# Layer 0 feature step regrouped over PSUM banks, its node bias added early, and the later layers' weights loaded up front

A Trainium2 kernel in Tile, reviewed for correctness before it was run.

## The reference

~~~python
import numpy as np
import jax
import jax.numpy as jnp
def _softmax(x, axis=-1):
    return jax.nn.softmax(x, axis=axis)
def _gelu(x):
    return jax.nn.gelu(x, approximate=True)
def _silu(x):
    return jax.nn.silu(x)
def _sigmoid(x):
    return jax.nn.sigmoid(x)
def _layernorm(x, axis=-1, eps=1e-5):
    m = jnp.mean(x, axis=axis, keepdims=True)
    v = jnp.var(x, axis=axis, keepdims=True)
    return (x - m) / jnp.sqrt(v + eps)
def _scatter_add(tgt, idx, src, axis=0):
    return tgt.at[idx].add(src)
def _segment_sum(src, seg, n):
    return jax.ops.segment_sum(src, seg, n)
kernel_name = 'mk_adj_resnorm_d4_adj_64_a9a1d7'
def setup_inputs(seed: int = 0):
    np.random.seed(seed)
    _w = jnp.asarray
    def _rec_inputs():
        import jax
        import jax.numpy as jnp
        _gk = jax.random.key(seed)
        x = -0.0002928 + 1 * jax.random.normal(jax.random.fold_in(_gk, 1), (8, 2048, 64), jnp.float32)
        _w = (1.0 + jnp.arange(2048, dtype=jnp.float32)) ** -0.5
        _w = _w / _w.mean()
        _pij = jnp.clip(0.00195312 * _w[:, None] * _w[None, :], 0.0, 1.0)
        _a = jax.random.uniform(jax.random.fold_in(_gk, 2), (2048, 2048)) < _pij
        _a = jnp.logical_or(_a, jnp.swapaxes(_a, -1, -2))
        _a = jnp.logical_or(_a, jnp.eye(2048, dtype=bool))
        _af = _a.astype(jnp.float32)
        _af = _af / jnp.maximum(_af.sum(-1, keepdims=True), 1.0)
        adj = _af
        return x, adj
    x, adj = _rec_inputs()
    def _L0_gnn_setup():
        import jax, jax.numpy as jnp
        import numpy as np
        key = jax.random.key(seed)
        ks = jax.random.split(key, 5)
        B, N, IN, OUT, K, D = (32, 2048, 64, 64, 3, 16)
        x = jax.random.normal(ks[0], (B, N, IN), dtype=jnp.float32)
        A = jax.random.uniform(ks[1], (N, N), dtype=jnp.float32)
        A = A / jnp.sum(A, axis=-1, keepdims=True)
        embedding = jax.random.normal(ks[2], (N, D), dtype=jnp.float32) * 0.3
        weight = jax.random.normal(ks[3], (D, K, IN, OUT), dtype=jnp.float32) * 0.1
        bias = jax.random.normal(ks[4], (D, OUT), dtype=jnp.float32) * 0.1
        return {'x': x, 'A': A, 'embedding': embedding, 'weight': weight, 'bias': bias}
    _L0_gnn_all = _L0_gnn_setup()
    _L0_gnn_in = {k: v for k, v in _L0_gnn_all.items() if k in ('embedding', 'weight', 'bias', )}
    del _L0_gnn_all
    def _L1_gnn_setup():
        import jax, jax.numpy as jnp
        import numpy as np
        B, N, F, L = (4, 8192, 64, 2)
        key = jax.random.key(seed)
        k1, k2, k3 = jax.random.split(key, 3)
        x = jax.random.normal(k1, (B, N, F), dtype=jnp.float32)
        net_params = jax.random.normal(k2, (L * F * F,), dtype=jnp.float32)
        A = jax.random.normal(k3, (N, N), dtype=jnp.float32)
        return {'x': x, 't': 0, 'net_params': net_params, 'A': A}
    _L1_gnn_all = _L1_gnn_setup()
    _L1_gnn_in = {k: v for k, v in _L1_gnn_all.items() if k in ('net_params', )}
    del _L1_gnn_all
    def _L2_gnn_setup():
        import jax, jax.numpy as jnp
        import numpy as np
        B, N, F_IN, F_OUT = (65536, 17, 64, 64)
        key = jax.random.key(seed)
        k1, k2, k3, k4 = jax.random.split(key, 4)
        x = jax.random.normal(k1, (B, N, F_IN), dtype=jnp.float32)
        adj = jax.random.uniform(k2, (N, N), dtype=jnp.float32)
        adj = (adj + adj.T) * 0.5
        weight_self = jax.random.normal(k3, (F_IN, F_OUT), dtype=jnp.float32) * (1.0 / np.sqrt(F_IN))
        weight_neighbor = jax.random.normal(k4, (F_IN, F_OUT), dtype=jnp.float32) * (1.0 / np.sqrt(F_IN))
        bias = jnp.zeros((F_OUT,), dtype=jnp.float32)
        return {'x': x, 'adj': adj, 'weight_self': weight_self, 'weight_neighbor': weight_neighbor, 'bias': bias}
    _L2_gnn_all = _L2_gnn_setup()
    _L2_gnn_in = {k: v for k, v in _L2_gnn_all.items() if k in ('weight_self', 'weight_neighbor', 'bias', )}
    del _L2_gnn_all
    def _L3_gnn_setup():
        import jax, jax.numpy as jnp
        import numpy as np
        B, N, IN_SIZE, K, OUT = (32, 2048, 64, 2, 64)
        NUM_MATRICES = 2 * K + 1
        key = jax.random.key(seed)
        k1, k2, k3, k4 = jax.random.split(key, 4)
        inputs_and_state = jax.random.normal(k1, (B, N, IN_SIZE), dtype=jnp.float32)
        support0 = jax.random.uniform(k2, (N, N), dtype=jnp.float32) / N
        support1 = jax.random.uniform(k3, (N, N), dtype=jnp.float32) / N
        fan_in, fan_out = (IN_SIZE * NUM_MATRICES, OUT)
        std = 1.414 * np.sqrt(2.0 / (fan_in + fan_out))
        weight = jax.random.normal(k4, (fan_in, fan_out), dtype=jnp.float32) * std
        bias = jnp.zeros((OUT,), dtype=jnp.float32)
        return {'inputs_and_state': inputs_and_state, 'support0': support0, 'support1': support1, 'weight': weight, 'bias': bias}
    _L3_gnn_all = _L3_gnn_setup()
    _L3_gnn_in = {k: v for k, v in _L3_gnn_all.items() if k in ('weight', 'bias', )}
    del _L3_gnn_all
    return {
        "x": x,
        "adj": adj,
        "L0_gnn_embedding": _L0_gnn_in["embedding"],
        "L0_gnn_weight": _L0_gnn_in["weight"],
        "L0_gnn_bias": _L0_gnn_in["bias"],
        "L1_gnn_net_params": _L1_gnn_in["net_params"],
        "L2_gnn_weight_self": _L2_gnn_in["weight_self"],
        "L2_gnn_weight_neighbor": _L2_gnn_in["weight_neighbor"],
        "L2_gnn_bias": _L2_gnn_in["bias"],
        "L3_gnn_weight": _L3_gnn_in["weight"],
        "L3_gnn_bias": _L3_gnn_in["bias"],
    }
def reference(x, adj, L0_gnn_embedding, L0_gnn_weight, L0_gnn_bias, L1_gnn_net_params, L2_gnn_weight_self, L2_gnn_weight_neighbor, L2_gnn_bias, L3_gnn_weight, L3_gnn_bias):
    import jax
    import jax.numpy as jnp
    def _L0_gnn_ref(x, A, embedding, weight, bias):
        import jax, jax.numpy as jnp
        import numpy as np
        K = weight.shape[1]
        N = A.shape[-2]
        w = jnp.einsum('nd,dkio->nkio', embedding, weight)
        b = jnp.einsum('nd,do->no', embedding, bias)
        As = [jnp.eye(N, dtype=x.dtype)]
        if K > 1:
            As.append(A)
        for _ in range(2, K):
            As.append(2.0 * (A @ As[-1]) - As[-2])
        A_stack = jnp.stack(As, 0)
        x_g = jnp.einsum('knm,bmc->bnkc', A_stack, x)
        out = jnp.einsum('bnki,nkio->bno', x_g, w)
        return out + b
    def _L1_gnn_ref(x, t, net_params, A):
        import jax, jax.numpy as jnp
        import numpy as np
        B, N, F, L = (4, 8192, 64, 2)
        weights = net_params.reshape(L, F, F)
        z = x.reshape(-1, A.shape[1], F)
        for i in range(L):
            h = jnp.einsum('mn,bnf->bmf', A, z)
            z = jnp.einsum('bmf,fg->bmg', h, weights[i])
            z = jax.nn.relu(z)
        return z
    def _L2_gnn_ref(x, adj, weight_self, weight_neighbor, bias):
        import jax, jax.numpy as jnp
        import numpy as np
        B, N, F_IN, F_OUT = (65536, 17, 64, 64)
        out_self = jnp.einsum('bni,io->bno', x, weight_self)
        x_neighbors = jnp.einsum('nm,bmi->bni', adj, x)
        out_neighbors = jnp.einsum('bni,io->bno', x_neighbors, weight_neighbor)
        return out_self + out_neighbors + bias
    def _L3_gnn_ref(inputs_and_state, support0, support1, weight, bias):
        import jax, jax.numpy as jnp
        import numpy as np
        B, N, IN_SIZE, K, OUT = (32, 2048, 64, 2, 64)
        NUM_MATRICES = 2 * K + 1
        x0 = inputs_and_state
        x_stack = [x0]
        for support in (support0, support1):
            x1 = jnp.einsum('ij,bjk->bik', support, x0)
            x_stack.append(x1)
            x_prev, x_curr = (x0, x1)
            for _ in range(2, K + 1):
                x2 = 2.0 * jnp.einsum('ij,bjk->bik', support, x_curr) - x_prev
                x_stack.append(x2)
                x_prev, x_curr = (x_curr, x2)
        x_cat = jnp.concatenate(x_stack, axis=-1)
        out = jnp.einsum('bnf,fo->bno', x_cat, weight) + bias
        return out
    x = _layernorm(x + _L0_gnn_ref(x, adj, L0_gnn_embedding, L0_gnn_weight, L0_gnn_bias), axis=-1)
    x = _layernorm(x + _L1_gnn_ref(x, 0, L1_gnn_net_params, adj), axis=-1)
    x = _layernorm(x + _L2_gnn_ref(x, adj, L2_gnn_weight_self, L2_gnn_weight_neighbor, L2_gnn_bias), axis=-1)
    x = _layernorm(x + _L3_gnn_ref(x, adj, adj, L3_gnn_weight, L3_gnn_bias), axis=-1)
    return x
_drawn_inputs = setup_inputs
def setup_inputs(seed=0):
    import zlib
    import numpy as np
    out = dict(_drawn_inputs(seed))
    spreads = {'L2_gnn_bias': (0.0, 0.1), 'L3_gnn_bias': (0.0, 0.1)}
    factors = {}
    for name, (base, spread) in spreads.items():
        noise = np.random.default_rng([zlib.crc32(name.encode()), seed]).standard_normal(out[name].shape)
        drawn = base * np.exp(spread * noise) if base else spread * noise
        out[name] = jnp.asarray(drawn.astype(out[name].dtype))
    for name, factor in factors.items():
        out[name] = (out[name] * factor).astype(out[name].dtype)
    return out
~~~

## The kernel before

This version passed the check below.

~~~python
from contextlib import ExitStack
import concourse.bass as bass
import concourse.tile as tile
from concourse import mybir
from concourse.bass import ts
from concourse.masks import make_identity
from concourse._compat import with_exitstack
F32 = mybir.dt.float32
AF = mybir.ActivationFunctionType
ALU = mybir.AluOpType
AX = mybir.AxisListType
PSUM = bass.MemoryType.PSUM
DRAM = bass.MemoryType.DRAM
P = 128
EPS = 1e-5
GW = 512
TG = GW // P
A11, A12, A22, S1, S2, S3, S4 = range(7)
class Pump:
    def __init__(self):
        self.jobs = []
        self.rate = 1
        self.gate = None
        self.owed = 0
    def add(self, gen):
        self.jobs.append(gen)
    def mark(self):
        self.gate = self.jobs[-1] if self.jobs else None
    def pass_mark(self):
        while self.gate in self.jobs:
            self.step(1)
    def step(self, n=1):
        self.owed += n
        n, self.owed = int(self.owed), self.owed - int(self.owed)
        while n > 0 and self.jobs:
            try:
                next(self.jobs[0])
                n -= 1
            except StopIteration:
                self.jobs.pop(0)
    def drain(self):
        while self.jobs:
            self.step(1)
@with_exitstack
def kernel_body(
    ctx: ExitStack,
    tc: tile.TileContext,
    x: bass.AP,
    xT: bass.AP,
    blocks: bass.AP,
    emb: bass.AP,
    w_l0: bass.AP,
    b_l0: bass.AP,
    w_l1: bass.AP,
    w_self: bass.AP,
    w_neigh: bass.AP,
    b_l2: bass.AP,
    w_l3: bass.AP,
    b_l3: bass.AP,
    out: bass.AP,
):
    nc = tc.nc
    N, BF = x.shape
    D = emb.shape[1]
    F = b_l0.shape[1]
    B = BF // F
    NT = N // P
    NG = N // GW
    NP = B // 2
    DH = D // 2
    BLK = TG * GW
    big = ctx.enter_context(tc.tile_pool(name="big", bufs=1))
    const = ctx.enter_context(tc.tile_pool(name="const", bufs=1))
    small = ctx.enter_context(tc.tile_pool(name="small", bufs=1))
    ring = ctx.enter_context(tc.tile_pool(name="ring", bufs=4))
    ring2 = None
    sums = ctx.enter_context(tc.tile_pool(name="sums", bufs=1))
    dram = ctx.enter_context(tc.tile_pool(name="dram", bufs=1, space=DRAM))
    t1T = dram.tile([NP, P, N], F32, tag="t1T", name="t1T")
    pump = Pump()
    first = ExitStack()
    xy = big.tile([P, NT, 2, BF], F32, tag="xy", name="xy")
    x_v = x.rearrange("(t p) c -> p t c", p=P)
    out_v = out.rearrange("(t p) c -> p t c", p=P)
    comb = [dram.tile([8, P, BLK], F32, tag=f"comb{q}", name=f"comb{q}") for q in range(7)]
    def slice_chunk(ns, j):
        a = ring.tile([P, NG, TG * P], F32, tag="a", name="a")
        nc.sync.dma_start(a, blocks[:, j, :, ns].rearrange("i p m n -> p i (m n)"))
        return a
    chunks = {}
    for j in range(NG):
        chunks[0, j] = slice_chunk(0, j)
        tq = slice(j * TG, (j + 1) * TG)
        nc.scalar.dma_start(xy[:, tq, 0, :], x_v[:, tq, :])
    ident = const.tile([P, P], F32, tag="ident", name="ident")
    make_identity(nc, ident)
    def xcol(slot, t, p):
        return xy[:, t, slot, ts(p, 2 * F)]
    loads = 0
    def load(q, s):
        nonlocal loads
        loads += 1
        a = (ring if ring2 is None or loads % 3 else ring2).tile([P, TG, TG, P], F32, tag="a", name="a")
        if q in (A11, A12, A22) and s < 4:
            i, j = {A11: (0, 0), A12: (0, 2), A22: (2, 2)}[q]
            nc.sync.dma_start(a, blocks[i + s // 2, j + s % 2])
        else:
            nc.sync.dma_start(a, comb[q][s].rearrange("p (n m c) -> p n m c", n=TG, m=TG))
        return a
    def product(src, feature, between=None, rate=1):
        def quarter(h, c):
            return xy[:, h * NT // 2 : (h + 1) * NT // 2, src, c * 4 * F : (c + 1) * 4 * F]
        def add(out, a, b, op=ALU.add):
            nc.vector.tensor_tensor(out, a, b, op)
            return out
        def new_t():
            return sums.tile([P, NT // 2, 4 * F], F32, tag="T", name="T", bufs=3)
        def new_c():
            return sums.tile([P, 4, GW], F32, tag="C", name="C", bufs=4)
        def inner(q, b, finish):
            b11, b12, b21, b22 = (
                b[:, hm * TG : (hm + 1) * TG, ts(hc, 2 * F)] for hm in range(2) for hc in range(2)
            )
            def new():
                return sums.tile([P, TG, 2 * F], F32, tag="t", name="t", bufs=5)
            t1 = add(new(), b12, b11, ALU.subtract)
            t2 = add(new(), b22, t1, ALU.subtract)
            t3 = add(new(), b22, b12, ALU.subtract)
            t4 = add(new(), b21, t2, ALU.subtract)
            def mul(ps, s, xb, start, stop=True):
                a = load(q, s)
                for m in range(TG):
                    nc.tensor.matmul(
                        ps, xb[:, m, :], a[:, :, m, :], start=(start and m == 0),
                        stop=(m == TG - 1), skip_group_check=True,
                    )
                pump.step(pump.rate)
            def bank(n):
                return p_mm.tile([P, GW], F32, tag="mm", name=f"mm{n}")
            pa, pb = bank("a"), bank("b")
            mul(pa, 0, b11, True)
            p1 = sums.tile([P, GW], F32, tag="p1", name="p1")
            nc.scalar.copy(p1, pa)
            mul(pb, 5, t2, True)
            u2 = add(sums.tile([P, GW], F32, tag="u2", name="u2"), pb, p1)
            mul(pa, 1, b21, False)
            finish(0, pa, None)
            mul(pb, 6, t3, False)
            u3 = add(sums.tile([P, GW], F32, tag="u3", name="u3"), pb, p1)
            pc = bank("c")
            mul(pc, 4, t1, True)
            finish(3, pc, u3)
            mul(pb, 3, t4, False)
            finish(2, pb, p1)
            mul(pc, 7, b22, False)
            finish(1, pc, u2)
        def fresh(c):
            def finish(blk, ps, plus):
                if plus is None:
                    nc.scalar.copy(c[:, blk, :], ps)
                else:
                    add(c[:, blk, :], ps, plus)
            return finish
        def onto(c, base):
            def finish(blk, ps, plus):
                if plus is None:
                    add(c[:, blk, :], ps, base[:, blk, :])
                else:
                    tmp = sums.tile([P, GW], F32, tag="tmp", name="tmp", bufs=2)
                    add(tmp, ps, plus)
                    add(c[:, blk, :], tmp, base[:, blk, :])
            return finish
        def hand_over(c, ih, ch):
            for blk in range(4):
                pump.add(feature(2 * ih + blk // 2, 2 * ch + blk % 2, c[:, blk, :]))
        b11, b12, b21, b22 = (quarter(h, c) for h in range(2) for c in range(2))
        pump.pass_mark()
        u, v = new_c(), new_c()
        inner(A11, b11, fresh(u))
        t1 = add(new_t(), b12, b11, ALU.subtract)
        inner(S1, t1, fresh(v))
        pump.drain()
        pump.rate = rate
        if between is not None:
            between()
        t2 = add(new_t(), b22, t1, ALU.subtract)
        c = new_c()
        inner(A12, b21, onto(c, u))
        hand_over(c, 0, 0)
        inner(S2, t2, onto(u, u))
        c = new_c()
        add(c, u, v)
        inner(S4, b22, onto(c, c))
        hand_over(c, 0, 1)
        pump.mark()
        t3 = add(new_t(), b22, b12, ALU.subtract)
        add(t2, b21, t2, ALU.subtract)
        inner(S3, t3, onto(u, u))
        add(v, v, u)
        hand_over(v, 1, 1)
        inner(A22, t2, onto(u, u))
        hand_over(u, 1, 0)
    def to_nodes(dst, pool, tiles, p, hT):
        pt = pool.tile([P, TG, P], F32, tag="pt", name="pt_n")
        for k in range(TG):
            nc.tensor.transpose(pt[:, k, :], hT[:, ts(k, P)], ident)
        nc.scalar.copy(xy[:, tiles, dst, ts(p, 2 * F)], pt)
    def layernorm(i, c, slot, bias=None, store=False):
        cols = slice(c * BF // 2, (c + 1) * BF // 2)
        tiles = slice(i * TG, (i + 1) * TG)
        shape = [P, TG, B // 2, F]
        v = xy[:, tiles, slot, cols].rearrange("p t (b f) -> p t b f", f=F)
        if bias is not None:
            nc.vector.tensor_tensor(v, v, bias.to_broadcast(shape), ALU.add)
        sm = small.tile(shape[:3], F32, tag="sm", name="sm", bufs=2)
        nc.vector.tensor_reduce(sm, v, AX.X, ALU.add)
        nc.vector.scalar_tensor_tensor(
            v, sm.unsqueeze(3).to_broadcast(shape), -1.0 / F, v, ALU.mult, ALU.add
        )
        sq = small.tile(shape, F32, tag="sq", name="sq")
        nc.scalar.activation(sq, v, AF.Square)
        yield
        ss = small.tile(shape[:3], F32, tag="ss", name="ss")
        nc.vector.tensor_reduce(ss, sq, AX.X, ALU.add)
        nc.vector.tensor_scalar(ss, ss, 1.0 / F, EPS, ALU.mult, ALU.add)
        rs = small.tile(shape[:3], F32, tag="rs", name="rs")
        nc.vector.reciprocal(rs, ss)
        nc.scalar.activation(rs, rs, AF.Sqrt)
        nw = small.tile(shape[:3], F32, tag="nw", name="nw")
        nc.vector.tensor_tensor(nw, rs, rs, ALU.mult)
        nc.vector.scalar_tensor_tensor(nw, nw, -0.5, ss, ALU.mult, ALU.mult)
        nc.vector.scalar_tensor_tensor(rs, nw, 1.5, rs, ALU.add, ALU.mult)
        nc.vector.tensor_tensor(v, v, rs.unsqueeze(3).to_broadcast(shape), ALU.mult)
        if store:
            nc.sync.dma_start(out_v[:, tiles, cols], xy[:, tiles, slot, cols])
        yield
    def then(feature, finish):
        seen = set()
        def both(i, p, hT):
            yield from feature(i, p, hT)
            seen.add((i, p))
            if (i, p ^ 1) in seen:
                yield from finish(i, p // 2)
        return both
    if True:
        l0 = first.enter_context(tc.tile_pool(name="l0", bufs=1))
        wn = l0.tile([P, 3, D, F], F32, tag="wn", name="wn")
        for k in range(2):
            half = slice(k * F, (k + 1) * F)
            for n in range(3):
                nc.gpsimd.dma_start(wn[half, n], w_l0[:, n].rearrange("d i o -> i d o"))
        e_sb = l0.tile([P, NT, D], F32, tag="e_sb", name="e_sb")
        nc.gpsimd.dma_start(e_sb, emb.rearrange("(t p) d -> p t d", p=P))
        bias0 = l0.tile([D, F], F32, tag="bias0", name="bias0")
        nc.gpsimd.dma_start(bias0, b_l0)
        nc.vector.tensor_tensor(wn[:, 0], wn[:, 0], wn[:, 2], ALU.subtract)
        nc.vector.tensor_scalar(wn[:, 2], wn[:, 2], 2.0, None, ALU.mult)
        def prepare(ns, ch):
            def add(out, a, b, op=ALU.add):
                nc.vector.tensor_tensor(out, a, b, op)
            def keep(q, s0, src):
                dst = comb[q][s0 : s0 + 4].rearrange("s p (n c) -> p s n c", n=TG)
                nc.gpsimd.dma_start(dst[:, :, ns], src)
            def inner(q, q00, q01, q10, q11):
                s = sums.tile([P, 4, GW], F32, tag="C", name="si", bufs=4)
                add(s[:, 0], q10, q11)
                add(s[:, 1], s[:, 0], q00, ALU.subtract)
                add(s[:, 2], q00, q10, ALU.subtract)
                add(s[:, 3], q01, s[:, 1], ALU.subtract)
                keep(q, 4, s)
            def raw(I, J):
                return [ch[2 * J + b][:, 2 * I + a] for a in range(2) for b in range(2)]
            def outer(a, b, op):
                s = sums.tile([P, 2, 2, GW], F32, tag="T", name="so", bufs=3)
                for c in range(2):
                    add(s[:, :, c], a(c), b(c), op)
                return s
            def rq(I, J):
                return lambda c: ch[2 * J + c][:, 2 * I : 2 * I + 2]
            def sq(s):
                return lambda c: s[:, :, c]
            def put(q, s):
                flat = s.rearrange("p a b c -> p (a b) c")
                keep(q, 0, flat)
                inner(q, *(flat[:, k] for k in range(4)))
            inner(A11, *raw(0, 0))
            inner(A12, *raw(0, 1))
            inner(A22, *raw(1, 1))
            s1 = outer(rq(1, 0), rq(1, 1), ALU.add)
            put(S1, s1)
            s2 = outer(sq(s1), rq(0, 0), ALU.subtract)
            put(S2, s2)
            s4 = outer(rq(0, 1), sq(s2), ALU.subtract)
            put(S4, s4)
            s3 = outer(rq(0, 0), rq(1, 0), ALU.subtract)
            put(S3, s3)
        with tc.tile_pool(name="p_n", bufs=4, space=PSUM) as p_n, tc.tile_pool(
            name="p_tn", bufs=2, space=PSUM
        ) as p_tn:
            for ns in range(TG):
                tiles = slice(ns, NT, TG)
                ps = [p_n.tile([P, GW], F32, tag="mm", name="ps_n") for p in range(NP)]
                ch = [chunks.pop((ns, j)) for j in range(NG)]
                prepare(ns, ch)
                for j in range(NG):
                    for p in range(NP):
                        for m in range(TG):
                            nc.tensor.matmul(
                                ps[p],
                                xcol(0, TG * j + m, p),
                                ch[j][:, :, ts(m, P)],
                                start=(j == 0 and m == 0),
                                stop=(j == NG - 1 and m == TG - 1),
                            )
                        pump.step()
                for p in range(NP):
                    hT = sums.tile([P, GW], F32, tag="tmp", name="hT", bufs=2)
                    nc.scalar.copy(hT, ps[p])
                    nc.sync.dma_start(
                        t1T[p].rearrange("f (i n c) -> f i n c", i=NG, n=TG)[:, :, ns],
                        hT.rearrange("f (i c) -> f i c", i=NG),
                    )
                    def back(p=p, hT=hT, tiles=tiles):
                        to_nodes(1, p_tn, tiles, p, hT)
                        yield
                    pump.add(back())
                if ns + 1 < TG:
                    for j in range(NG):
                        chunks[ns + 1, j] = slice_chunk(ns + 1, j)
            pump.drain()
        p_mm = ctx.enter_context(tc.tile_pool(name="p_mm", bufs=3, space=PSUM))
        if True:
            p_y = first.enter_context(tc.tile_pool(name="p_y", bufs=2, space=PSUM))
            p_t = first.enter_context(tc.tile_pool(name="p_t", bufs=1, space=PSUM))
            order = [
                (2 * ih + k // 2, 2 * ch + k % 2)
                for ih, ch in ((0, 0), (0, 1), (1, 1), (1, 0)) for k in range(4)
            ]
            fetched = {}
            def fetch(k):
                if k < len(order):
                    i, p = order[k]
                    fetched[i, p] = [l0.tile([P, GW], F32, tag=n, name=n, bufs=2) for n in ("xT", "tT")]
                    for tile_, src in zip(fetched[i, p], (xT, t1T)):
                        nc.sync.dma_start(tile_, src[p][:, ts(i, GW)])
            def feature0(g, p, hT):
                if (g, p) == order[0]:
                    fetch(0)
                fetch(order.index((g, p)) + 1)
                terms = fetched.pop((g, p)) + [hT]
                for k in range(TG):
                    t = g * TG + k
                    acc = xy[:, t, 0, ts(p, 2 * F)].rearrange("p (b f) -> p b f", f=F)
                    s = l0.tile([P, DH, 2, F], F32, tag="s", name="s", bufs=2)
                    for h in range(2):
                        dh = slice(h * DH, (h + 1) * DH)
                        y = p_y.tile([P, 2, DH * F], F32, tag="y", name="y")
                        for n in range(3):
                            for b in range(2):
                                half = slice(b * F, (b + 1) * F)
                                nc.tensor.matmul(
                                    y[:, b, :], terms[n][half, ts(k, P)], wn[half, n, dh, :],
                                    start=(n == 0), stop=(n == 2),
                                )
                        for d in range(DH):
                            e = e_sb[:, t, h * DH + d : h * DH + d + 1]
                            if d % 2:
                                nc.scalar.activation(
                                    s[:, h * DH // 2 + d // 2], y[:, :, ts(d, F)], AF.Copy, scale=e
                                )
                            else:
                                nc.vector.scalar_tensor_tensor(
                                    acc, y[:, :, ts(d, F)], e, acc, ALU.mult, ALU.add
                                )
                    n = DH // 2
                    while n:
                        nc.gpsimd.tensor_tensor(s[:, :n], s[:, :n], s[:, n : 2 * n], ALU.add)
                        n //= 2
                    nc.gpsimd.tensor_tensor(acc, acc, s[:, 0], ALU.add)
                    yield
            def finish0(i, c):
                pe = p_t.tile([P, TG, P], F32, tag="pt", name="pe")
                for k in range(TG):
                    nc.tensor.transpose(pe[:D, k, :], e_sb[:, i * TG + k, :], ident)
                eT = sums.tile([D, TG, P], F32, tag="tmp", name="eT", bufs=2)
                nc.scalar.copy(eT, pe[:D])
                pb = p_t.tile([P, TG, F], F32, tag="pt", name="pb")
                for k in range(TG):
                    nc.tensor.matmul(pb[:, k, :], eT[:, k, :], bias0, start=True, stop=True)
                yield from layernorm(i, c, 0, pb.unsqueeze(2))
            product(1, then(feature0, finish0), rate=1.5)
    W1A, W1B, W2N, W2S, W3X, W3A, W3AA = range(7)
    wd = w3 = b2 = b3 = late = p_z = None
    def to_late():
        nonlocal wd, w3, b2, b3, late, p_t, p_z, ring2
        first.close()
        late = ctx.enter_context(tc.tile_pool(name="late", bufs=1))
        ring2 = ctx.enter_context(tc.tile_pool(name="ring2", bufs=2))
        p_t = ctx.enter_context(tc.tile_pool(name="p_t2", bufs=2, space=PSUM))
        p_z = ctx.enter_context(tc.tile_pool(name="p_z", bufs=2, space=PSUM))
        wd = late.tile([P, 7, P], F32, tag="wd", name="wd")
        w3 = late.tile([P, 5, F], F32, tag="w3", name="w3")
        nc.gpsimd.memset(wd, 0.0)
        for k in range(2):
            half = slice(k * F, (k + 1) * F)
            for i, src in ((W1A, w_l1[0]), (W1B, w_l1[1]), (W2N, w_neigh), (W2S, w_self)):
                nc.gpsimd.dma_start(wd[half, i, half], src)
            nc.gpsimd.dma_start(w3[half], w_l3.rearrange("(k i) o -> i k o", i=F))
        b2 = late.tile([P, F], F32, tag="b2", name="b2")
        nc.gpsimd.dma_start(b2, b_l2.to_broadcast([P, F]))
        b3 = late.tile([P, F], F32, tag="b3", name="b3")
        nc.gpsimd.dma_start(b3, b_l3.to_broadcast([P, F]))
        for k in range(2):
            half = slice(k * F, (k + 1) * F)
            nc.vector.tensor_tensor(wd[half, W3A, half], w3[half, 1], w3[half, 3], ALU.add)
            nc.vector.tensor_tensor(w3[half, 2], w3[half, 2], w3[half, 4], ALU.add)
            nc.vector.tensor_tensor(wd[half, W3X, half], w3[half, 0], w3[half, 2], ALU.subtract)
            nc.vector.tensor_scalar(wd[half, W3AA, half], w3[half, 2], 2.0, None, ALU.mult)
    def pair_transposed(g, p, slot):
        pt = p_t.tile([P, GW], F32, tag="pt", name="pt2")
        for k in range(TG):
            nc.tensor.transpose(pt[:, ts(k, P)], xy[:, g * TG + k, slot, ts(p, 2 * F)], ident)
        xT = late.tile([P, GW], F32, tag=f"xT{slot}", name=f"xT{slot}")
        nc.scalar.copy(xT, pt)
        return xT
    def project(terms):
        z = p_z.tile([P, TG, P], F32, tag="z", name="z")
        for k in range(TG):
            for n, (aT, w) in enumerate(terms):
                nc.tensor.matmul(
                    z[:, k, :], aT[:, ts(k, P)], wd[:, w, :],
                    start=(n == 0), stop=(n == len(terms) - 1),
                )
        return z
    def row(b):
        return b.unsqueeze(1).unsqueeze(1)
    def part(g, p, slot):
        return xy[:, g * TG : (g + 1) * TG, slot, ts(p, 2 * F)]
    def feature1a(g, p, hT):
        nc.scalar.activation(part(g, p, 1), project([(hT, W1A)]), AF.Relu)
        yield
    def feature1b(g, p, hT):
        z = project([(hT, W1B)])
        nc.vector.scalar_tensor_tensor(part(g, p, 0), z, 0.0, part(g, p, 0), ALU.max, ALU.add)
        yield
    product(0, feature1a, to_late)
    product(1, then(feature1b, lambda i, c: layernorm(i, c, 0)))
    def feature2(g, p, hT):
        z = project([(pair_transposed(g, p, 0), W2S), (hT, W2N)])
        nc.vector.tensor_tensor(part(g, p, 1), z, part(g, p, 0), ALU.add)
        yield
    product(0, then(feature2, lambda i, c: layernorm(i, c, 1, row(b2))))
    def feature3a(g, p, hT):
        to_nodes(0, p_t, slice(g * TG, (g + 1) * TG), p, hT)
        yield
    def feature3(g, p, hT):
        x0 = pair_transposed(g, p, 1)
        x1 = pair_transposed(g, p, 0)
        yield
        z = project([(x0, W3X), (x1, W3A), (hT, W3AA)])
        nc.vector.tensor_tensor(part(g, p, 1), z, part(g, p, 1), ALU.add)
        yield
    product(1, feature3a)
    product(0, then(feature3, lambda i, c: layernorm(i, c, 1, row(b3), store=True)))
    pump.drain()
def kernel(
    x, adj, L0_gnn_embedding, L0_gnn_weight, L0_gnn_bias, L1_gnn_net_params,
    L2_gnn_weight_self, L2_gnn_weight_neighbor, L2_gnn_bias, L3_gnn_weight, L3_gnn_bias,
):
    import numpy as np
    import concourse.bacc as bacc
    from concourse.bass_utils import run_bass_kernel_spmd
    x = np.asarray(x)
    B, N, F = x.shape
    cut = np.asarray(adj).reshape(4, 4, 128, 4, 4, 128)
    layout = [
        ("x", x.transpose(1, 0, 2).reshape(N, B * F)),
        ("xT", x.transpose(0, 2, 1).reshape(B // 2, 2 * F, N)),
        ("blocks", cut.transpose(0, 3, 5, 1, 4, 2)),
        ("emb", np.asarray(L0_gnn_embedding)),
        ("w_l0", np.asarray(L0_gnn_weight)),
        ("b_l0", np.asarray(L0_gnn_bias)),
        ("w_l1", np.asarray(L1_gnn_net_params).reshape(2, F, F)),
        ("w_self", np.asarray(L2_gnn_weight_self)),
        ("w_neigh", np.asarray(L2_gnn_weight_neighbor)),
        ("b_l2", np.asarray(L2_gnn_bias).reshape(1, F)),
        ("w_l3", np.asarray(L3_gnn_weight)),
        ("b_l3", np.asarray(L3_gnn_bias).reshape(1, F)),
    ]
    nc = bacc.Bacc("TRN2", target_bir_lowering=False, num_devices=1)
    arrays, args = {}, []
    for name, a in layout:
        a = np.ascontiguousarray(a)
        arrays[f"in_{name}"] = a
        args.append(
            nc.dram_tensor(f"in_{name}", a.shape, mybir.dt.from_np(a.dtype), kind="ExternalInput").ap()
        )
    args.append(nc.dram_tensor("out", (N, B * F), F32, kind="ExternalOutput").ap())
    with tile.TileContext(nc) as tc:
        kernel_body(tc, *args)
    r = run_bass_kernel_spmd(nc, [arrays], core_ids=[0])
    o = np.asarray(r.results[0]["out"])
    return np.ascontiguousarray(o.reshape(N, B, F).transpose(1, 0, 2))
~~~

## The change

The change shortens the layer 0 feature step. Each half of the depth dimension is split into two PSUM tiles, `y0` for VectorE and `y1` for ScalarE, so the two engines drain different banks while consecutive matmuls alternate between row halves. The node bias is now computed once at the start from a host-transposed embedding `embT` and added to `xy` slot 0 during the last slice of the first product. The weights of the later layers are loaded and summed during the first product, so `to_late` only opens pools.

~~~diff
--- before.py
+++ after.py
@@ -48,8 +48,9 @@
     x: bass.AP,
     xT: bass.AP,
     blocks: bass.AP,
     emb: bass.AP,
+    embT: bass.AP,
     w_l0: bass.AP,
     b_l0: bass.AP,
     w_l1: bass.AP,
     w_self: bass.AP,
@@ -66,9 +67,9 @@
     B = BF // F
     NT = N // P
     NG = N // GW
     NP = B // 2
-    DH = D // 2
+    DQ = D // 4
     BLK = TG * GW
     big = ctx.enter_context(tc.tile_pool(name="big", bufs=1))
     const = ctx.enter_context(tc.tile_pool(name="const", bufs=1))
     small = ctx.enter_context(tc.tile_pool(name="small", bufs=1))
@@ -93,8 +94,12 @@
         tq = slice(j * TG, (j + 1) * TG)
         nc.scalar.dma_start(xy[:, tq, 0, :], x_v[:, tq, :])
     ident = const.tile([P, P], F32, tag="ident", name="ident")
     make_identity(nc, ident)
+    W1A, W1B, W2N, W2S, W3X, W3A, W3AA = range(7)
+    wd = const.tile([P, 7, P], F32, tag="wd", name="wd")
+    b2 = const.tile([P, F], F32, tag="b2", name="b2")
+    b3 = const.tile([P, F], F32, tag="b3", name="b3")
     def xcol(slot, t, p):
         return xy[:, t, slot, ts(p, 2 * F)]
     loads = 0
     def load(q, s):
@@ -243,19 +248,35 @@
                 yield from finish(i, p // 2)
         return both
     if True:
         l0 = first.enter_context(tc.tile_pool(name="l0", bufs=1))
-        wn = l0.tile([P, 3, D, F], F32, tag="wn", name="wn")
-        for k in range(2):
-            half = slice(k * F, (k + 1) * F)
-            for n in range(3):
-                nc.gpsimd.dma_start(wn[half, n], w_l0[:, n].rearrange("d i o -> i d o"))
         e_sb = l0.tile([P, NT, D], F32, tag="e_sb", name="e_sb")
         nc.gpsimd.dma_start(e_sb, emb.rearrange("(t p) d -> p t d", p=P))
-        bias0 = l0.tile([D, F], F32, tag="bias0", name="bias0")
-        nc.gpsimd.dma_start(bias0, b_l0)
-        nc.vector.tensor_tensor(wn[:, 0], wn[:, 0], wn[:, 2], ALU.subtract)
-        nc.vector.tensor_scalar(wn[:, 2], wn[:, 2], 2.0, None, ALU.mult)
+        wn = l0.tile([P, 3, D, F], F32, tag="wn", name="wn")
+        def load_weights():
+            for k in range(2):
+                half = slice(k * F, (k + 1) * F)
+                for n in range(3):
+                    nc.gpsimd.dma_start(wn[half, n], w_l0[:, n].rearrange("d i o -> i d o"))
+            nc.gpsimd.memset(wd, 0.0)
+            w3 = l0.tile([P, 5, F], F32, tag="tT", name="w3", bufs=2)
+            for k in range(2):
+                half = slice(k * F, (k + 1) * F)
+                for i, src in ((W1A, w_l1[0]), (W1B, w_l1[1]), (W2N, w_neigh), (W2S, w_self)):
+                    nc.gpsimd.dma_start(wd[half, i, half], src)
+                nc.gpsimd.dma_start(w3[half], w_l3.rearrange("(k i) o -> i k o", i=F))
+            nc.gpsimd.dma_start(b2, b_l2.to_broadcast([P, F]))
+            nc.gpsimd.dma_start(b3, b_l3.to_broadcast([P, F]))
+            return w3
+        def sum_weights(w3):
+            nc.vector.tensor_tensor(wn[:, 0], wn[:, 0], wn[:, 2], ALU.subtract)
+            nc.vector.tensor_scalar(wn[:, 2], wn[:, 2], 2.0, None, ALU.mult)
+            for k in range(2):
+                half = slice(k * F, (k + 1) * F)
+                nc.vector.tensor_tensor(wd[half, W3A, half], w3[half, 1], w3[half, 3], ALU.add)
+                nc.vector.tensor_tensor(w3[half, 2], w3[half, 2], w3[half, 4], ALU.add)
+                nc.vector.tensor_tensor(wd[half, W3X, half], w3[half, 0], w3[half, 2], ALU.subtract)
+                nc.vector.tensor_scalar(wd[half, W3AA, half], w3[half, 2], 2.0, None, ALU.mult)
         def prepare(ns, ch):
             def add(out, a, b, op=ALU.add):
                 nc.vector.tensor_tensor(out, a, b, op)
             def keep(q, s0, src):
@@ -295,14 +316,26 @@
             s3 = outer(rq(0, 0), rq(1, 0), ALU.subtract)
             put(S3, s3)
         with tc.tile_pool(name="p_n", bufs=4, space=PSUM) as p_n, tc.tile_pool(
             name="p_tn", bufs=2, space=PSUM
-        ) as p_tn:
+        ) as p_tn, tc.tile_pool(name="p_b", bufs=1, space=PSUM) as p_b:
+            bias0 = sums.tile([D, F], F32, tag="p1", name="bias0")
+            nc.gpsimd.dma_start(bias0, b_l0)
+            pb = p_b.tile([P, NT, F], F32, tag="pb", name="pb")
+            for g in range(NG):
+                eT = l0.tile([D, GW], F32, tag="xT", name="eT", bufs=2)
+                nc.gpsimd.dma_start(eT, embT[:, ts(g, GW)])
+                for k in range(TG):
+                    nc.tensor.matmul(pb[:, g * TG + k, :], eT[:, ts(k, P)], bias0, start=True, stop=True)
             for ns in range(TG):
                 tiles = slice(ns, NT, TG)
                 ps = [p_n.tile([P, GW], F32, tag="mm", name="ps_n") for p in range(NP)]
                 ch = [chunks.pop((ns, j)) for j in range(NG)]
                 prepare(ns, ch)
+                if ns == 0:
+                    w3 = load_weights()
+                if ns == 1:
+                    sum_weights(w3)
                 for j in range(NG):
                     for p in range(NP):
                         for m in range(TG):
                             nc.tensor.matmul(
@@ -312,8 +345,12 @@
                                 start=(j == 0 and m == 0),
                                 stop=(j == NG - 1 and m == TG - 1),
                             )
                         pump.step()
+                    if ns == TG - 1:
+                        v = xy[:, j * TG : (j + 1) * TG, 0, :].rearrange("p t (b f) -> p t b f", f=F)
+                        bias = pb[:, j * TG : (j + 1) * TG, :].unsqueeze(2).to_broadcast([P, TG, B, F])
+                        nc.vector.tensor_tensor(v, v, bias, ALU.add)
                 for p in range(NP):
                     hT = sums.tile([P, GW], F32, tag="tmp", name="hT", bufs=2)
                     nc.scalar.copy(hT, ps[p])
                     nc.sync.dma_start(
@@ -330,9 +367,8 @@
             pump.drain()
         p_mm = ctx.enter_context(tc.tile_pool(name="p_mm", bufs=3, space=PSUM))
         if True:
             p_y = first.enter_context(tc.tile_pool(name="p_y", bufs=2, space=PSUM))
-            p_t = first.enter_context(tc.tile_pool(name="p_t", bufs=1, space=PSUM))
             order = [
                 (2 * ih + k // 2, 2 * ch + k % 2)
                 for ih, ch in ((0, 0), (0, 1), (1, 1), (1, 0)) for k in range(4)
             ]
@@ -350,73 +386,48 @@
                 terms = fetched.pop((g, p)) + [hT]
                 for k in range(TG):
                     t = g * TG + k
                     acc = xy[:, t, 0, ts(p, 2 * F)].rearrange("p (b f) -> p b f", f=F)
-                    s = l0.tile([P, DH, 2, F], F32, tag="s", name="s", bufs=2)
                     for h in range(2):
-                        dh = slice(h * DH, (h + 1) * DH)
-                        y = p_y.tile([P, 2, DH * F], F32, tag="y", name="y")
+                        s = l0.tile([P, DQ, 2, F], F32, tag="s", name="s", bufs=3)
+                        ys = [p_y.tile([P, 2, DQ * F], F32, tag=f"y{c}", name=f"y{c}") for c in range(2)]
                         for n in range(3):
-                            for b in range(2):
-                                half = slice(b * F, (b + 1) * F)
-                                nc.tensor.matmul(
-                                    y[:, b, :], terms[n][half, ts(k, P)], wn[half, n, dh, :],
-                                    start=(n == 0), stop=(n == 2),
-                                )
-                        for d in range(DH):
-                            e = e_sb[:, t, h * DH + d : h * DH + d + 1]
-                            if d % 2:
-                                nc.scalar.activation(
-                                    s[:, h * DH // 2 + d // 2], y[:, :, ts(d, F)], AF.Copy, scale=e
-                                )
-                            else:
-                                nc.vector.scalar_tensor_tensor(
-                                    acc, y[:, :, ts(d, F)], e, acc, ALU.mult, ALU.add
-                                )
-                    n = DH // 2
-                    while n:
-                        nc.gpsimd.tensor_tensor(s[:, :n], s[:, :n], s[:, n : 2 * n], ALU.add)
-                        n //= 2
+                            for c in range(2):
+                                for b in range(2):
+                                    half = slice(b * F, (b + 1) * F)
+                                    d0 = h * 2 * DQ + (c ^ b) * DQ
+                                    nc.tensor.matmul(
+                                        ys[c ^ b][:, b, :], terms[n][half, ts(k, P)],
+                                        wn[half, n, d0 : d0 + DQ, :],
+                                        start=(n == 0), stop=(n == 2), skip_group_check=True,
+                                    )
+                        for d in range(DQ):
+                            d0 = h * 2 * DQ + d
+                            nc.vector.scalar_tensor_tensor(
+                                acc, ys[0][:, :, ts(d, F)], e_sb[:, t, d0 : d0 + 1], acc, ALU.mult, ALU.add
+                            )
+                            d0 += DQ
+                            nc.scalar.activation(
+                                s[:, d], ys[1][:, :, ts(d, F)], AF.Copy, scale=e_sb[:, t, d0 : d0 + 1]
+                            )
+                        nc.gpsimd.tensor_tensor(s[:, :2], s[:, :2], s[:, 2:], ALU.add)
+                        if h == 0:
+                            s0 = s
+                    nc.gpsimd.tensor_tensor(s[:, :2], s[:, :2], s0[:, :2], ALU.add)
+                    nc.gpsimd.tensor_tensor(s[:, 0], s[:, 0], s[:, 1], ALU.add)
                     nc.gpsimd.tensor_tensor(acc, acc, s[:, 0], ALU.add)
                     yield
             def finish0(i, c):
-                pe = p_t.tile([P, TG, P], F32, tag="pt", name="pe")
-                for k in range(TG):
-                    nc.tensor.transpose(pe[:D, k, :], e_sb[:, i * TG + k, :], ident)
-                eT = sums.tile([D, TG, P], F32, tag="tmp", name="eT", bufs=2)
-                nc.scalar.copy(eT, pe[:D])
-                pb = p_t.tile([P, TG, F], F32, tag="pt", name="pb")
-                for k in range(TG):
-                    nc.tensor.matmul(pb[:, k, :], eT[:, k, :], bias0, start=True, stop=True)
-                yield from layernorm(i, c, 0, pb.unsqueeze(2))
-            product(1, then(feature0, finish0), rate=1.5)
-    W1A, W1B, W2N, W2S, W3X, W3A, W3AA = range(7)
-    wd = w3 = b2 = b3 = late = p_z = None
+                yield from layernorm(i, c, 0)
+            product(1, then(feature0, finish0), rate=2)
+    late = p_t = p_z = None
     def to_late():
-        nonlocal wd, w3, b2, b3, late, p_t, p_z, ring2
+        nonlocal late, p_t, p_z, ring2
         first.close()
         late = ctx.enter_context(tc.tile_pool(name="late", bufs=1))
         ring2 = ctx.enter_context(tc.tile_pool(name="ring2", bufs=2))
         p_t = ctx.enter_context(tc.tile_pool(name="p_t2", bufs=2, space=PSUM))
         p_z = ctx.enter_context(tc.tile_pool(name="p_z", bufs=2, space=PSUM))
-        wd = late.tile([P, 7, P], F32, tag="wd", name="wd")
-        w3 = late.tile([P, 5, F], F32, tag="w3", name="w3")
-        nc.gpsimd.memset(wd, 0.0)
-        for k in range(2):
-            half = slice(k * F, (k + 1) * F)
-            for i, src in ((W1A, w_l1[0]), (W1B, w_l1[1]), (W2N, w_neigh), (W2S, w_self)):
-                nc.gpsimd.dma_start(wd[half, i, half], src)
-            nc.gpsimd.dma_start(w3[half], w_l3.rearrange("(k i) o -> i k o", i=F))
-        b2 = late.tile([P, F], F32, tag="b2", name="b2")
-        nc.gpsimd.dma_start(b2, b_l2.to_broadcast([P, F]))
-        b3 = late.tile([P, F], F32, tag="b3", name="b3")
-        nc.gpsimd.dma_start(b3, b_l3.to_broadcast([P, F]))
-        for k in range(2):
-            half = slice(k * F, (k + 1) * F)
-            nc.vector.tensor_tensor(wd[half, W3A, half], w3[half, 1], w3[half, 3], ALU.add)
-            nc.vector.tensor_tensor(w3[half, 2], w3[half, 2], w3[half, 4], ALU.add)
-            nc.vector.tensor_tensor(wd[half, W3X, half], w3[half, 0], w3[half, 2], ALU.subtract)
-            nc.vector.tensor_scalar(wd[half, W3AA, half], w3[half, 2], 2.0, None, ALU.mult)
     def pair_transposed(g, p, slot):
         pt = p_t.tile([P, GW], F32, tag="pt", name="pt2")
         for k in range(TG):
             nc.tensor.transpose(pt[:, ts(k, P)], xy[:, g * TG + k, slot, ts(p, 2 * F)], ident)
@@ -477,8 +488,9 @@
         ("x", x.transpose(1, 0, 2).reshape(N, B * F)),
         ("xT", x.transpose(0, 2, 1).reshape(B // 2, 2 * F, N)),
         ("blocks", cut.transpose(0, 3, 5, 1, 4, 2)),
         ("emb", np.asarray(L0_gnn_embedding)),
+        ("embT", np.asarray(L0_gnn_embedding).T),
         ("w_l0", np.asarray(L0_gnn_weight)),
         ("b_l0", np.asarray(L0_gnn_bias)),
         ("w_l1", np.asarray(L1_gnn_net_params).reshape(2, F, F)),
         ("w_self", np.asarray(L2_gnn_weight_self)),
~~~

## The check

The check is the build for the chip, then a run in the instruction-level simulator with its race detector on. The run must end, and the outputs must be finite and agree with the reference within bounds. The ways it can end:

A. it passes
B. a data race: two accesses to the same memory (SBUF, PSUM or DRAM) that nothing orders, a PSUM bank conflict among them
C. a semaphore race: a wait that different increments can meet, or an increment or clear that is not ordered with a wait and can change what the wait sees
D. deadlock or hang: instructions wait on each other for ever, whether the build finds the cycle, the simulator stops, or the run times out
E. NaN or inf turns up in an output or on the way
F. wrong values: finite, but they differ from the reference by more than the check allows
G. a read of memory that was never written or still holds another tile's data, or an access out of bounds
H. the build refuses the kernel: no space, an operand or instruction that the hardware rules do not allow, or a check of the builder such as low-precision accumulation
I. the chip stops the program with an error

## The review, before the run

**SBUF space.** Bytes per partition:
- `xy` 65536
- const 4608 (`ident`, `wd`, `b2`, `b3`)
- small 4416
- ring 32768
- sums 77824
- l0 27648 (`e_sb` 1024, `wn` 12288, `xT` 4096, `tT` 4096, `s` 3×2048)

The total is 212800, against 212992 for 208 KiB. It fits with 192 bytes to spare, so a few reserved constants matter. The late phase needs 4096 + 16384, less than l0 frees.

**PSUM space.** First product: `p_n` 4 + `p_tn` 2 + `pb` 2 (4 KiB) = 8 banks. Second: `p_mm` 3 + `y0`, `y1` at two buffers each = 7. Late: 3 + 2 + 2 = 7. All fit.

**Shared tags.**
- `bias0` borrows `p1`; the `eT` tiles borrow `xT` with two slots. The third `eT` waits only for matmuls that need `bias0` and `eT` 0, both earlier on the queue.
- `w3` borrows `tT` and is last used in `sum_weights` at `ns == 1`, before any `fetch`.
- `s` has three slots; `s0` and the second `s` are held together and one is free. No cycle.

**Early bias.** `pb[:, g * TG + k, :]` matches node tile t and the `(b f)` columns. Each slice is one start/stop matmul, so later starts in the bank cannot hurt its data. The add to slot 0 follows the last matmuls that read those tiles at `ns == TG - 1`. Later consumers take x from `xT` in DRAM, and `acc` wants x plus bias. Safe.

**Weights.** The `wd` memset, its sub-block DMAs and the sums are tracked tile accesses. The argument order with `embT` agrees in `layout` and the signature. The `nonlocal` names are bound.

**Pump.** `order` still matches `hand_over`; a rate of 2 only emits jobs earlier. `first.close()` still comes after `pump.drain()`.

**Least trusted: accumulation in `feature0`.** Before, `y` was `[P, 2, DH * F]` with DH·F = 512, so each `y[:, b, :]` owned a whole 2 KiB bank. Now DQ·F = 256, and `ys[c]` holds both b halves in one bank, 1 KiB each. The n loop is outermost and every group uses `start=(n == 0)`. The issue order is:

- n=0: y0[:,0] start, y1[:,1] start, y1[:,0] start, y0[:,1] start
- n=1: the same four without start
- n=2: the same

The Trainium skill's "PSUM — Partial Sum Buffer" says that a start clears the written bits of the whole 2 KiB bank in every quadrant written, and that a later matmul without start overwrites where the bit is clear. Each output covers 128 partitions, so all four quadrants are hit.

In bank y0, the start on [:,1] clears the bits of columns 0–255 that [:,0] had just set. At n=1, [:,0] finds them clear and overwrites its n=0 partial sum. n=2 then adds normally. In bank y1 the roles swap: [:,1] starts first and loses its n=0 term.

The lost term is x·(W0 − W2), the identity part of the Chebyshev sum. It vanishes for b=0 in depths 0–3 and 8–11, and for b=1 in depths 4–7 and 12–15. That is half the identity contributions for every node and batch. With weights near 0.1 and embeddings near 0.3, the whole identity term is of order one beside x, so the layer normalisation cannot hide it and three layers follow.

`skip_group_check=True` silences the group check that would object to two open groups in one bank. Nothing becomes NaN, because the overwrite stores finite data. Tile's dependencies do not help, since the matmuls already run in program order on one engine. A start only on the first matmul issued in each bank would have been right, that is, y0 at b=0 and y1 at b=1.

Two row halves writing the same bank back to back (y1[:,1], then y1[:,0]) is a smaller bank-conflict risk.

A 0.11, B 0.03, C 0.01, D 0.02, E 0.01, F 0.76, G 0.02, H 0.04, I 0.00
Forecast: F

## The result

The version failed with a data race.

~~~text
PsumBankConflict: PSUM bank conflict (core 0): PE WRITE(y1_1086) and the earlier PE WRITE(y1_1086) both use PSUM bank 5, partitions 0-31, and nothing orders them: the earlier instruction is PE instruction #426 and engine PE is only synchronized with PE instructions through #412. PSUM collision: two Tensor Engine matmuls from different row tiles (stationary operands at SBUF partitions 64 and 0, tiling mode 64x128) write the same PSUM bank quadrant (partitions 0-127 and 0-127) without ordering. The PE array runs different row tiles of one tiling mode concurrently; on trn2 this is NRT error 1004 (PSUM_COLLISION) at 4 or more fp32 columns per matmul and silently wrong sums at 1-2 columns. Order the two with a semaphore wait, or put them on different banks. (neuron-cc's scheduler fences such pairs, in a pass concourse does not run; Tile serializes the accesses to each PSUM bank.)
Prior Instruction I-1088 :  PE Matmult wait:S[DMASW4_49]>=48 out=[dt.float32@y1_1086_set+256:[[512, 128], [1, 256]]] in=[dt.float32@wn_106_set+196864:[[3072, 64], [1, 256]], dt.float32@xT_1076_set+32768:[[512, 64], [1, 128]]] start_tensor_calc=True stop_tensor_calc=False tile_size=(64, 128) tile_position=(64, 0) 
Current Instruction I-1089 :  PE Matmult out=[dt.float32@y1_1086_set:[[512, 128], [1, 256]]] in=[dt.float32@wn_106_set+256:[[3072, 64], [1, 256]], dt.float32@xT_1076_set:[[512, 64], [1, 128]]] start_tensor_calc=True stop_tensor_calc=False tile_size=(64, 128) tile_position=(0, 0) 
~~~

## The repair

A later version passed the same check. Against the failing version:

~~~diff
--- before.py
+++ after.py
@@ -68,7 +68,7 @@
     NT = N // P
     NG = N // GW
     NP = B // 2
-    DQ = D // 4
+    DH = D // 2
     BLK = TG * GW
     big = ctx.enter_context(tc.tile_pool(name="big", bufs=1))
     const = ctx.enter_context(tc.tile_pool(name="const", bufs=1))
@@ -102,6 +102,8 @@
     def xcol(slot, t, p):
         return xy[:, t, slot, ts(p, 2 * F)]
     loads = 0
+    banks = 0
+    p_mm2 = None
     def load(q, s):
         nonlocal loads
         loads += 1
@@ -141,7 +143,10 @@
                     )
                 pump.step(pump.rate)
             def bank(n):
-                return p_mm.tile([P, GW], F32, tag="mm", name=f"mm{n}")
+                nonlocal banks
+                banks += 1
+                pool = p_mm if p_mm2 is None or banks % 3 else p_mm2
+                return pool.tile([P, GW], F32, tag="mm", name=f"mm{n}")
             pa, pb = bank("a"), bank("b")
             mul(pa, 0, b11, True)
             p1 = sums.tile([P, GW], F32, tag="p1", name="p1")
@@ -149,29 +154,28 @@
             mul(pb, 5, t2, True)
             u2 = add(sums.tile([P, GW], F32, tag="u2", name="u2"), pb, p1)
             mul(pa, 1, b21, False)
-            finish(0, pa, None)
+            finish(0, pa, None, None)
             mul(pb, 6, t3, False)
             u3 = add(sums.tile([P, GW], F32, tag="u3", name="u3"), pb, p1)
             pc = bank("c")
             mul(pc, 4, t1, True)
-            finish(3, pc, u3)
+            finish(3, pc, u3, u3)
             mul(pb, 3, t4, False)
-            finish(2, pb, p1)
+            finish(2, pb, p1, u3)
             mul(pc, 7, b22, False)
-            finish(1, pc, u2)
+            finish(1, pc, u2, u2)
         def fresh(c):
-            def finish(blk, ps, plus):
+            def finish(blk, ps, plus, tmp):
                 if plus is None:
                     nc.scalar.copy(c[:, blk, :], ps)
                 else:
                     add(c[:, blk, :], ps, plus)
             return finish
         def onto(c, base):
-            def finish(blk, ps, plus):
+            def finish(blk, ps, plus, tmp):
                 if plus is None:
                     add(c[:, blk, :], ps, base[:, blk, :])
                 else:
-                    tmp = sums.tile([P, GW], F32, tag="tmp", name="tmp", bufs=2)
                     add(tmp, ps, plus)
                     add(c[:, blk, :], tmp, base[:, blk, :])
             return finish
@@ -351,7 +355,7 @@
                         bias = pb[:, j * TG : (j + 1) * TG, :].unsqueeze(2).to_broadcast([P, TG, B, F])
                         nc.vector.tensor_tensor(v, v, bias, ALU.add)
                 for p in range(NP):
-                    hT = sums.tile([P, GW], F32, tag="tmp", name="hT", bufs=2)
+                    hT = sums.tile([P, GW], F32, tag=f"u{2 + p % 2}", name="hT")
                     nc.scalar.copy(hT, ps[p])
                     nc.sync.dma_start(
                         t1T[p].rearrange("f (i n c) -> f i n c", i=NG, n=TG)[:, :, ns],
@@ -365,9 +369,9 @@
                     for j in range(NG):
                         chunks[ns + 1, j] = slice_chunk(ns + 1, j)
             pump.drain()
-        p_mm = ctx.enter_context(tc.tile_pool(name="p_mm", bufs=3, space=PSUM))
+        p_mm = ctx.enter_context(tc.tile_pool(name="p_mm", bufs=2, space=PSUM))
         if True:
-            p_y = first.enter_context(tc.tile_pool(name="p_y", bufs=2, space=PSUM))
+            p_y = first.enter_context(tc.tile_pool(name="p_y", bufs=3, space=PSUM))
             order = [
                 (2 * ih + k // 2, 2 * ch + k % 2)
                 for ih, ch in ((0, 0), (0, 1), (1, 1), (1, 0)) for k in range(4)
@@ -387,44 +391,43 @@
                 for k in range(TG):
                     t = g * TG + k
                     acc = xy[:, t, 0, ts(p, 2 * F)].rearrange("p (b f) -> p b f", f=F)
+                    s = l0.tile([P, DH, 2, F], F32, tag="s", name="s", bufs=2)
                     for h in range(2):
-                        s = l0.tile([P, DQ, 2, F], F32, tag="s", name="s", bufs=3)
-                        ys = [p_y.tile([P, 2, DQ * F], F32, tag=f"y{c}", name=f"y{c}") for c in range(2)]
+                        y = p_y.tile([P, 2, DH * F], F32, tag="y", name="y")
                         for n in range(3):
-                            for c in range(2):
-                                for b in range(2):
-                                    half = slice(b * F, (b + 1) * F)
-                                    d0 = h * 2 * DQ + (c ^ b) * DQ
-                                    nc.tensor.matmul(
-                                        ys[c ^ b][:, b, :], terms[n][half, ts(k, P)],
-                                        wn[half, n, d0 : d0 + DQ, :],
-                                        start=(n == 0), stop=(n == 2), skip_group_check=True,
-                                    )
-                        for d in range(DQ):
-                            d0 = h * 2 * DQ + d
-                            nc.vector.scalar_tensor_tensor(
-                                acc, ys[0][:, :, ts(d, F)], e_sb[:, t, d0 : d0 + 1], acc, ALU.mult, ALU.add
-                            )
-                            d0 += DQ
-                            nc.scalar.activation(
-                                s[:, d], ys[1][:, :, ts(d, F)], AF.Copy, scale=e_sb[:, t, d0 : d0 + 1]
-                            )
-                        nc.gpsimd.tensor_tensor(s[:, :2], s[:, :2], s[:, 2:], ALU.add)
+                            for b in range(2):
+                                half = slice(b * F, (b + 1) * F)
+                                nc.tensor.matmul(
+                                    y[:, b, :], terms[n][half, ts(k, P)],
+                                    wn[half, n, h * DH : (h + 1) * DH, :],
+                                    start=(n == 0), stop=(n == 2),
+                                )
+                        for d in range(DH):
+                            e = e_sb[:, t, h * DH + d : h * DH + d + 1]
+                            if h == 0:
+                                nc.vector.scalar_tensor_tensor(
+                                    acc, y[:, :, ts(d, F)], e, acc, ALU.mult, ALU.add
+                                )
+                            else:
+                                nc.scalar.activation(s[:, d], y[:, :, ts(d, F)], AF.Copy, scale=e)
                         if h == 0:
-                            s0 = s
-                    nc.gpsimd.tensor_tensor(s[:, :2], s[:, :2], s0[:, :2], ALU.add)
-                    nc.gpsimd.tensor_tensor(s[:, 0], s[:, 0], s[:, 1], ALU.add)
+                            yield
+                    n = DH // 2
+                    while n:
+                        nc.gpsimd.tensor_tensor(s[:, :n], s[:, :n], s[:, n : 2 * n], ALU.add)
+                        n //= 2
                     nc.gpsimd.tensor_tensor(acc, acc, s[:, 0], ALU.add)
                     yield
             def finish0(i, c):
                 yield from layernorm(i, c, 0)
-            product(1, then(feature0, finish0), rate=2)
+            product(1, then(feature0, finish0), rate=4)
     late = p_t = p_z = None
     def to_late():
-        nonlocal late, p_t, p_z, ring2
+        nonlocal late, p_t, p_z, p_mm2, ring2
         first.close()
         late = ctx.enter_context(tc.tile_pool(name="late", bufs=1))
         ring2 = ctx.enter_context(tc.tile_pool(name="ring2", bufs=2))
+        p_mm2 = ctx.enter_context(tc.tile_pool(name="p_mm2", bufs=1, space=PSUM))
         p_t = ctx.enter_context(tc.tile_pool(name="p_t2", bufs=2, space=PSUM))
         p_z = ctx.enter_context(tc.tile_pool(name="p_z", bufs=2, space=PSUM))
     def pair_transposed(g, p, slot):
~~~

## Which parts matter

Each of these was run through the same check:

- the repair without its part at lines 174 to 354 (from `tmp = sums.tile([P, GW], F32, tag="tmp", name="tmp", bufs=2)`) of the failing version: was refused by the build ("ValueError: Not enough space for pool "l0" with 29 kb per partition, max_allocated=0 in MemoryType.SB. There was 27.03125 kb per partition left /   Pool allocated at kernel.py:256 /   line 516, in kernel: kernel_body(tc, *args)")
- the repair without its part at lines 421 to 428 (from `product(1, then(feature0, finish0), rate=2)`) of the failing version: passed the check

## Why

**The fault.** The failing version gives each `ys[c]` the shape `[P, 2, DQ * F]`. With DQ·F = 256 fp32 columns, one `b` half takes 1 KiB, so both halves share one 2 KiB bank. The stationary operand is `terms[n][half, ts(k, P)]`, and `half` starts at partition 0 for `b = 0` and at 64 for `b = 1`. The two halves of one bank are therefore written from two different row tiles of the array.

For n = 0 the loops issue these matmuls, where `c ^ b` picks the tile:

1. c=0, b=0: `y0[:, 0]`, row tile 0
2. c=0, b=1: `y1[:, 1]`, row tile 64
3. c=1, b=0: `y1[:, 0]`, row tile 0
4. c=1, b=1: `y0[:, 1]`, row tile 64

The message reports matmuls 2 and 3. The prior instruction writes `y1_1086_set+256` with `tile_position=(64, 0)`. Its `wn` offset is 196864 = 64·3072 + 256, which means partition 64, n = 0 and depth 4. The current one writes `y1_1086_set` with `tile_position=(0, 0)` and `wn` offset 256. The `xT` offsets, 32768 = 64·512 and 0, give k = 0; depth 4 gives h = 0.

The current instruction carries no wait, and PE is synchronized only through #412 while the prior one is #426. Issue order on one engine is not ordering here, because the message says that the array runs different row tiles of one tiling mode concurrently.

The `c ^ b` order alternates row halves and banks within matmuls 1–2 and within 3–4. It puts 2 and 3 side by side in one bank. `y0` has the same defect between matmul 1 and matmul 4, and again between matmul 4 and the first matmul of n = 1.

**What was safe before.** The old `y` was `[P, 2, DH * F]` with DH·F = 512, so each `y[:, b, :]` owned a whole bank. Within `feature0` each bank saw only one row tile.

**The repair.** The rewritten `feature0` returns to `y = p_y.tile([P, 2, DH * F], F32, tag="y", name="y")`. It shares the drain by `h` instead: VectorE takes `h == 0` and ScalarE takes `h == 1`. Row half `b` always writes bank `b` of its slot, also when the slot is reused. The conflict is cured, not silenced, and `skip_group_check=True` is gone from these matmuls.

The lines at 174 to 354, which drop the `tmp` tag, do not touch the race. They make room: `s` grows from 3×2048 to 2×4096 bytes, so `l0` goes from 27 to 29 KiB. The run without them was refused with 27.03125 KiB left. Freeing `tmp` returns 4 KiB.

The lines at 421 to 428, which include `rate=4`, are not needed, since the run without them passed. With `p_mm` at two buffers and `p_y` at three, the count is 2 + 6 = 8 banks. Whether that split matters was not run separately; 3 + 4 banks would also fit.

**Not settled.** A second fault sits in the same lines. Each bank gets two `start=(n == 0)` groups, and by the Trainium skill's "PSUM — Partial Sum Buffer" the second start clears the first group's bits, so the n = 0 term is overwritten at n = 1. The run stopped before any output was compared, so this was not shown; the bank-per-half layout removes it too. The message says that Tile serializes accesses to each bank, yet this pair has no wait. The evidence does not say why, nor whether `skip_group_check=True` had a part in it.

## On a chip

Yes: by the Trainium skill's "PSUM — Partial Sum Buffer", two matmuls from different row tiles of one tiling mode into one bank and quadrant raise error 1004 at four or more fp32 columns, and these write 256 columns each. By the same page's rule on the written bits, with the starts taken in issue order, half of the n = 0 terms would also be lost.

## The review in hindsight

The review found the exact pair of the tool message and then set it aside: "Two row halves writing the same bank back to back (y1[:,1], then y1[:,0]) is a smaller bank-conflict risk." It gave B 0.03. The wrong step is that rating. The remark "the matmuls already run in program order on one engine" was made about the start flags; it does not answer the conflict, because program order does not keep two row tiles from running at once. It did not carry over that `half` starts at partition 0 or 64, so `terms[n][half, ts(k, P)]` puts the two matmuls on row tiles that run concurrently. With those row tiles, two facts in the code point to B: 256 columns per half, and both halves of `ys[c ^ b][:, b, :]` in one bank. That no wait stands between the two is shown by the tool message, not by the code.

It also did not ask which failure comes first. The race is reported at the third of the four matmuls of an n = 0 round, while wrong values need a finished run.

The work on the start flags follows the written-bit rule and names a plausible second fault in the same lines, but no run shows it. Its suggested cure, a start only on the first matmul in each bank, would leave both row tiles writing one bank.

The space verdict was right, though the build message implies 32 bytes to spare (27.03125 KiB against 27 KiB), not 192.

## What to carry to other kernels

When a change shrinks a PSUM tile so that two matmul outputs share a bank, list for each bank the start partition of every stationary operand that writes it. Matmuls of one tiling mode whose operands start at different row tiles and whose outputs share a quadrant need different banks, or a wait or an explicit drain between them; issue order on the Tensor Engine does not order them. Check the start flags in the same pass, since each start clears the written bits of the whole bank in the quadrants it writes. When two faults share the same lines, ask which one the check meets first.
